# A change to a kernel

A Trainium2 kernel in raw Bass. Each change is traced through the code before it is run; then its result is given, and at the end why.

## The kernel

This version passes the check below. Parts that the changes do not touch are left out, as marked.

~~~python
from contextlib import ExitStack
import numpy as np
import concourse.bass as bass
from concourse import mybir
F32 = mybir.dt.float32
F32R = mybir.dt.float32r
BF16 = mybir.dt.bfloat16
F16 = mybir.dt.float16
FP8 = mybir.dt.float8e4
I32 = mybir.dt.int32
U32 = mybir.dt.uint32
ALU = mybir.AluOpType
ACT = mybir.ActivationFunctionType
AX = mybir.AxisListType
P = 128
NT = 8
D = 256
EPS = 1e-5
MAGIC = 12582912.0
HALF = 1536.0
MAGIC_HALF = MAGIC + 0x6600
FAR = -float(2.0 ** 100)
# ... lines 23 to 29 stand in the diff
SC6 = float(np.float32(1.0) / np.sqrt(np.float32(192)))
WN = (("w1", 1408, 704 * 256), ("w3", 1408, 704 * 256), ("w2", 1536, 704 * 256), ("g2", 2048, 1 << 18),
      ("v2", 2048, 1 << 18), ("o2", 2048, 1 << 18))
class Count:
    def __init__(self, sem, base):
        self.sem, self.base = sem, base
    def at(self, n):
        return self.sem, self.base + n
class Signals:
    def __init__(self, nc, ctx):
        self.nc, self.ctx = nc, ctx
        self.sems, self.value = {}, {}
# ... lines 42 to 50 left out
class Room:
    def __init__(self, nc, at):
        self.nc, self.at = nc, at
    def __call__(self, name, shape, dt=F32):
# ... lines 55 to 57 left out
        n *= {F32: 4, F32R: 4, I32: 4, U32: 4, BF16: 2, FP8: 1}[dt]
        t = self.nc.alloc_sbuf_tensor_at(name, shape, dt, offset=self.at)
        self.at += (n + 31) // 32 * 32
        assert self.at <= self.nc.sbuf_usable_end
        return t
# ... lines 63 to 69 stand in the diff
    m.buf_out = nc.dram_tensor("rows_out", [NONE, D], F32, kind="Internal").ap()
    m.buf_bias = nc.dram_tensor("bias_parts", [3, 2048], BF16, kind="Internal").ap()
    a = Room(nc, (nc.sbuf_base + 31) // 32 * 32)
    m.X = a("X", [P, NT, D])
    hn = a.at
    m.HN = a("HN", [P, NT, D])
    m.ident, m.ones, m.before = [a(n, [P, P]) for n in ("ident", "ones", "before")]
    m.identb = a("identb", [P, P], BF16)
# ... lines 78 to 84 stand in the diff
    m.ids, m.seg = a("ids", [P, NT], I32), a("seg", [P, NT], I32)
    m.ge, m.em = a("ge", [P, 3, NT]), a("em", [P, 4, NT])
# ... lines 87 to 90 left out
    m.gw, m.rw = a("gw", [P, 6]), a("rw", [P, 6])
# ... lines 92 to 169 left out
    a.at = al.at
# ... lines 171 to 174 left out
    m.iota = a("iota", [P, 256])
    a = Room(nc, max(a.at, rest + 129312))
    seventh = a.at
    m.cosa = a("cosa", [P, 2, 256])
    m.sint = a("sint", [P, 256])
    top = a.at
# ... lines 181 to 203 left out
        both(m.w7f, m.w7l, a, e)
    assert a.at <= after_turned + 16384
# ... lines 206 to 219 stand in the diff
    assert a.at <= rest
    a = Room(nc, sixth)
    m.w7h.append(a("w7h3", [P, 640], F32R))
# ... lines 223 to 229 stand in the diff
        both(m.w7f, m.w7l, a, FIRST + e)
    m.sg7 = [a(f"sg7{i}", [96, 512]) for i in range(3)]
# ... lines 232 to 243 stand in the diff
    a = Room(nc, rest + NW * 5120 + 18 * 2048)
    m.rw7 += [a(f"rw7{i}", [P, 8, D]) for i in range(6, NT)]
    assert a.at <= seventh
def ffn_memory(a, ax, ag, al, tag, hid, bias):
# ... lines 248 to 256 left out
    if bias:
# ... lines 258 to 261 left out
    T.matmul(out, lh, rh, start=first, stop=False, **kw)
    T.matmul(out, lh, rl, start=False, stop=False, **kw)
    return T.matmul(out, ll, rh, start=False, stop=last, **kw)
# ... lines 265 to 275 stand in the diff
        V, m = self.nc.vector, self.m
        V.wait_ge(*x)
        V.bn_stats(m.st[:, t, :], m.X[:, t, :]).then_inc(self.bn.sem, 1)
        V.wait_ge(*self.bn.at(t + 1))
        V.bn_aggr(m.mv[:, t, :], m.st[:, t, :]).then_inc(self.mv.sem, 1)
    def vector_var(self, g):
        V, m = self.nc.vector, self.m
        p = slice(2 * g, 2 * g + 2)
        V.wait_ge(*self.mv.at(2 * g + 2))
        V.tensor_scalar(m.ve[:, p], m.mv[:, p, 1], EPS, self.width, ALU.add, ALU.mult).then_inc(self.var.sem, 1)
    def gpsimd_rstd(self, g):
        G, m = self.nc.gpsimd, self.m
        p = slice(2 * g, 2 * g + 2)
        G.wait_ge(*self.var.at(g + 1))
        G.tensor_tensor(m.rs[:, p], m.ve[:, p], m.neghalf[:], ALU.pow).then_inc(self.rstd.sem, 1)
    def vector_apply(self, g):
        V, m = self.nc.vector, self.m
        V.wait_ge(*self.rstd.at(g + 1))
# ... lines 294 to 299 stand in the diff
        if g >= 2:
            T.wait_ge(*self.htl.at(g - 1))
        for c in range(2):
            for j in range(2):
                i = T.transpose(m.B[g % 2][:, c * 256 + j * 128:c * 256 + j * 128 + 128],
                                m.HN[:, 2 * g + j, c * 128:c * 128 + 128], m.ident[:])
        i.then_inc(self.tr.sem, 1)
    def scalar_high(self, g):
        A, m = self.nc.scalar, self.m
# ... lines 309 to 312 left out
        V, m = self.nc.vector, self.m
# ... lines 314 to 342 left out
def begin(nc, io, m, sig):
# ... lines 344 to 349 left out
    def sync():
        S = nc.sync
        for g in range(4):
            S.dma_start(m.X[:, 2 * g:2 * g + 2, :], io["x"][:, 2 * g:2 * g + 2, :]).then_inc(m.ld_x[g].sem, 16)
# ... lines 354 to 363 left out
        for e in range(FIRST, LAST, 8):
            n = min(8, LAST - e)
            S.dma_start(m.buf_in[e * CAP:(e + n) * CAP, :].rearrange("(p r) n -> p r n", r=2 * n),
                        m.zt[0:96, :].unsqueeze(1).to_broadcast([96, 2 * n, ROW])).then_inc(m.zeroed.sem, 16)
    def gpsimd():
        G, c = nc.gpsimd, m.const
        G.memset(m.ident[:], 0.0).then_inc(c.sem, 1)
        G.wait_ge(*c.at(1))
        G.affine_select(out=m.ident[:], in_=m.ident[:], compare_op=ALU.not_equal, fill=1.0, base=0,
# ... lines 373 to 380 stand in the diff
        G.affine_select(out=m.before[:], in_=m.ones[:], compare_op=ALU.is_ge, fill=0.0, base=-1,
                        pattern=[[1, P]], channel_multiplier=-1).then_inc(c.sem, 1)
        G.tensor_copy(m.identb[:], m.ident[:]).then_inc(c.sem, 1)
        G.wait_ge(*c.at(10))
    return {"sync": sync, "gpsimd": gpsimd}
def l0x(nc, io, m, sig):
    T, V, A, G, B = nc.tensor, nc.vector, nc.scalar, nc.gpsimd, m.B
    norm = m.norm = Norm(nc, m, sig)
    x = m.x = sig("x", 32)
    done = m.xfinal = lambda t: x.at(16 * (t // 4) + 12 + t % 4 + 1)
    nxt = m.next_norm = Norm(nc, m, sig)
# ... lines 392 to 521 left out
def l0f(nc, io, m, sig):
    T, V, A, G, S, B = nc.tensor, nc.vector, nc.scalar, nc.gpsimd, nc.sync, m.B
# ... lines 524 to 528 left out
    nxt = m.next_norm = Norm(nc, m, sig, False, width=32.0)
# ... lines 530 to 561 left out
        for bank, wt in ((bg, gwv), (bu, uwv)):
# ... lines 563 to 593 left out
    def scalar():
        A.wait_ge(*m.ld_scale.at(48))
        A.wait_ge(*m.ld_ctx.at(16))
        for k in range(12):
            A.wait_ge(*up.at(k + 1))
            A.activation(m.sg0[k % 2][:], B[2 + 2 * (k % 2)][:], ACT.Silu,
                         scale=m.gs[:, k % 6:k % 6 + 1]).then_inc(gate.sem, 1)
# ... lines 601 to 662 left out
def l1x(nc, io, m, sig):
    T, V, A, G, S, B = nc.tensor, nc.vector, nc.scalar, nc.gpsimd, nc.sync, m.B
# ... lines 665 to 667 left out
    nxt = m.next_norm = Norm(nc, m, sig, False)
    hsh, hsl = sig("normed_hi", NT), sig("normed_lo", NT)
    sc, nm, ex, tr = [sig(n, 32) for n in ("scores", "neg_max", "exps", "probs_T")]
# ... lines 671 to 688 left out
        S.dma_start(m.iota[:], io["iota"].partition_broadcast(P)).then_inc(m.tabld.sem, 16)
# ... lines 690 to 795 left out
    def scalar():
        ffn = m.ahead[704]
        for k in range(20):
# ... lines 799 to 816 left out
            for i in heads:
                n = 2 * (k % 3) + i % 2
                A.wait_ge(*nm.at(2 * k + i % 2 + 1))
                for mc in range(2):
                    a = A.activation(m.p2[n][:, mc, :], B[2 * (k % 2) + i % 2][:, mc * 256:mc * 256 + 256], ACT.Exp,
                                     bias=m.nm2[n][:, mc:mc + 1], accum_out=m.su2[t % 2][:, mc, i:i + 1])
# ... lines 823 to 830 left out
    def vector():
        ffn = m.ahead[704]
        for k in range(20):
# ... lines 834 to 846 left out
            if k >= 5 and k % 2:
# ... lines 848 to 851 left out
                V.tensor_tensor(m.at2[t % 2][:], B[6][:, 0:256], m.rb2[t % 2][:], ALU.mult).then_inc(att.sem, 1)
# ... lines 853 to 870 left out
    def gpsimd_bias():
# ... lines 872 to 874 left out
        for i in range(2):
            G.tensor_scalar(m.bc[0][:, i, :], m.bc[0][:, i, :], m.rw[:, 3 + i:4 + i], 1.0, ALU.mult,
                            ALU.mult).then_inc(bsplit.sem, 1)
# ... lines 878 to 884 left out
    def gpsimd():
        for k in range(20):
# ... lines 887 to 895 left out
            if k >= 5 and k % 2:
                t = k // 2 - 2
                G.wait_ge(*att.at(t + 1))
                G.tensor_tensor(m.X[:, t, :], m.at2[t % 2][:], m.X[:, t, :], ALU.add).then_inc(x.sem, 1)
# ... lines 900 to 907 left out
def bitffn(nc, io, m, sig, f, hid, names, kidx, missing, bias, beside):
    T, V, A, G, S, B = nc.tensor, nc.vector, nc.scalar, nc.gpsimd, nc.sync, m.B
    nh, nk = hid // 2, (hid + 127) // 128
# ... lines 911 to 917 stand in the diff
    mx, mc, rc, dg, du = [sig(n, 4) for n in ("x_max", "x_clip", "x_recip", "x_gate_scale", "x_up_scale")]
    xq, xt, xqt, dm = [sig(n, NT) for n in ("x_quant", "x_quant_T", "x_quant_T_sbuf", "down")]
    hmx, hmc, hrc, dh, hq, ht, hqt = [sig(n, NT) for n in (
        "h_max", "h_clip", "h_recip", "h_scale", "h_quant", "h_quant_T", "h_quant_T_sbuf")]
    up, gate, hd = [sig(n, 2 * NT) for n in ("up", "gate", "hid_p" if bias else "hid")]
    if bias:
# ... lines 924 to 946 left out
    def tensor_turn_x(t):
# ... lines 948 to 958 left out
        xl = low_half(f.xf[t % 3][:], D)
        for c in range(2):
            i = T.transpose(pb[:, c * 128:c * 128 + 128], xl[:, c * 128:c * 128 + 128], m.identb[:])
        i.then_inc(xt.sem, 1)
# ... lines 963 to 1003 left out
    def scalar_turned_x(t):
        A.wait_ge(*xt.at(t + 1))
        A.activation(f.xqt[t % 2][:].rearrange("p c n -> p (c n)"), B[0][:].bitcast(F16)[:, 0:256], ACT.Copy,
                     bias=-HALF).then_inc(xqt.sem, 1)
        if bias:
            A.copy(f.xr[t % 2][0:9, :], B[0][:].bitcast(BF16)[0:9, 256:384]).then_inc(xr.sem, 1)
    def scalar_turned_h(t):
# ... lines 1011 to 1013 left out
        a = A.activation(f.hqt[t % 2][:, 0:full, :].rearrange("p c n -> p (c n)"), pb[:, 0:full * 128], ACT.Copy,
                         bias=-HALF)
# ... lines 1016 to 1018 left out
    def scalar_round_x(t):
# ... lines 1020 to 1022 left out
        A.activation(f.xf[t % 3][:], m.HN[:, t, :], ACT.Copy, scale=f.rc[:, t:t + 1],
                     bias=MAGIC_HALF).then_inc(xq.sem, 1)
    def scalar_round_h(t):
        A.wait_ge(*hrc.at(t + 1))
        A.activation(f.h[t % 3][:], f.h[t % 3][:], ACT.Copy, scale=f.hrc[:, t:t + 1],
                     bias=MAGIC_HALF).then_inc(hq.sem, 1)
# ... lines 1029 to 1044 left out
    def vector_max_h(t):
        w = slice(t, t + 1)
        V.wait_ge(*hd.at(2 * t + 2))
        V.tensor_reduce(f.hmx[:, w], f.h[t % 3][:], AX.X, ALU.max, apply_absolute_value=True).then_inc(hmx.sem, 1)
        V.wait_ge(*hmx.at(t + 1))
        V.tensor_scalar(f.hmc[:, w], f.hmx[:, w], EPS, 1.0 / 127.0, ALU.max, ALU.mult).then_inc(hmc.sem, 1)
        V.wait_ge(*hmc.at(t + 1))
        V.reciprocal(f.hrc[:, w], f.hmc[:, w]).then_inc(hrc.sem, 1)
    def vector_up(t):
# ... lines 1054 to 1057 left out
        for c2 in range(2):
            w = slice(c2 * nh, c2 * nh + nh)
            V.wait_ge(*gate.at(2 * t + c2 + 1))
            V.scalar_tensor_tensor(f.h[t % 3][:, w], B[3 + 2 * c2][:, 0:nh], f.du[:, t:t + 1], f.sg[c2][:], ALU.mult,
                                   ALU.mult).then_inc(hd.sem, 1)
    def vector_max_x(t):
        w, p = slice(t, t + 2), t // 2
        V.wait_ge(*norm.hn.at(t + 2))
        V.tensor_reduce(f.mx[:, w], m.HN[:, w, :], AX.X, ALU.max, apply_absolute_value=True).then_inc(mx.sem, 1)
        V.wait_ge(*mx.at(p + 1))
        V.tensor_scalar(f.mc[:, w], f.mx[:, w], EPS, 1.0 / 127.0, ALU.max, ALU.mult).then_inc(mc.sem, 1)
        V.wait_ge(*mc.at(p + 1))
        V.reciprocal(f.rc[:, w], f.mc[:, w]).then_inc(rc.sem, 1)
    def vector_add(t):
# ... lines 1072 to 1075 left out
        V.scalar_tensor_tensor(m.X[:, t, :], B[7][:, 0:D], f.dh[:, t:t + 1], m.X[:, t, :], ALU.mult,
                               ALU.add).then_inc(x.sem, 1)
    def vector():
# ... lines 1079 to 1082 left out
        for k in range(3, NT + 5):
# ... lines 1084 to 1087 left out
            if k == 4:
                norm.vector_apply(3)
# ... lines 1090 to 1092 left out
                nxt.vector_stats(k - 6, done(k - 6))
            if k in (7, 9, 11):
# ... lines 1095 to 1102 stand in the diff
                vector_add(k - 5)
    def gpsimd_scales(t):
# ... lines 1105 to 1108 left out
        G.tensor_scalar(f.dg[:, w], f.mc[:, w], m.gw[:, kidx[0]:kidx[0] + 1], 1.0, ALU.mult, ALU.mult).then_inc(dg.sem, 1)
        G.tensor_scalar(f.du[:, w], f.mc[:, w], m.gw[:, kidx[1]:kidx[1] + 1], 1.0, ALU.mult, ALU.mult).then_inc(du.sem, 1)
        if bias:
            G.wait_ge(*rc.at(p + 1))
            for i, r in enumerate((f.rc, f.r1, f.r2)):
                G.tensor_copy(f.r9[:, w, 3 * i:3 * i + 3], r[:, w].unsqueeze(2).to_broadcast([P, 2, 3])).then_inc(
# ... lines 1115 to 1120 left out
    def gpsimd_scale_h(t):
        w = slice(t, t + 1)
        G.wait_ge(*hmc.at(t + 1))
        G.tensor_scalar(f.dh[:, w], f.hmc[:, w], m.gw[:, kidx[2]:kidx[2] + 1], 1.0, ALU.mult, ALU.mult).then_inc(dh.sem, 1)
    def gpsimd_bias(t):
        G.tensor_tensor(m.X[:, t, :], m.X[:, t, :], m.bb[:], ALU.add).then_inc(xb.sem, 1)
    def gpsimd():
        norm.gpsimd_rstd(3)
        if bias:
            G.wait_ge(*m.biasld.at(48))
        for k in range(3, NT + 5):
# ... lines 1132 to 1134 left out
                gpsimd_scale_h(k - 3)
            if bias and k < NT + 3:
# ... lines 1137 to 1142 stand in the diff
    ahead.vector_max_x, ahead.gpsimd_scales = vector_max_x, gpsimd_scales
    parts = {"tensor": tensor, "scalar": scalar, "vector": vector, "gpsimd": gpsimd}
    if bias:
        parts["sync"] = sync
    return parts
def l2x(nc, io, m, sig):
    T, V, A, G, S, B = nc.tensor, nc.vector, nc.scalar, nc.gpsimd, nc.sync, m.B
    norm, prev = m.next_norm, m.xfinal
    x = m.x = sig("x", NT)
    done = m.xfinal = lambda t: x.at(t + 1)
    nxt = m.next_norm = Norm(nc, m, sig, False)
    pj, pjh, pjl = sig("qkv", 12), sig("qkv_hi", 12), sig("qkv_lo", 12)
    sc, nm, bi, ex, ri, tr = [sig(n, NT) for n in ("scores", "neg_max", "exp_bias", "exps", "recip", "probs_T")]
# ... lines 1156 to 1350 left out
    A, G = nc.scalar, nc.gpsimd
# ... lines 1352 to 1364 left out
def keys(nc, io, m, sig):
    T, V, A, G, S, B = nc.tensor, nc.vector, nc.scalar, nc.gpsimd, nc.sync, m.B
# ... lines 1367 to 1369 left out
    rope, turned, added, roph = [sig(n, c) for n, c in (
        ("rope_keys", 4), ("rope_turned", 4), ("rope_added", 2), ("rope_hi", 4))]
    m.keys_done = sig("keys", 4)
    unit, rows, m.rows_done = sig("ident_fp32r", 1), sig("value_rows", 1), sig("value_rows_sbuf", 1)
# ... lines 1374 to 1424 left out
    def scalar(k):
# ... lines 1426 to 1428 left out
        if 11 <= k < 13:
            for t in range(4 * k - 44, 4 * k - 40):
                A.activation(m.nm6[:, t, :], m.iota[:], ACT.Square,
                             bias=m.segf[:, t:t + 1]).then_inc(square.sem, 1)
# ... lines 1433 to 1480 left out
    T, V, A, G, B = nc.tensor, nc.vector, nc.scalar, nc.gpsimd, m.B
# ... lines 1482 to 1576 left out
def l3x(nc, io, m, sig):
    T, V, A, G, B = nc.tensor, nc.vector, nc.scalar, nc.gpsimd, m.B
# ... lines 1579 to 1581 left out
    m.next_norm = Norm(nc, m, sig, rows=m.row7[:, :, 0:D])
# ... lines 1583 to 1587 left out
    sc, mn, ex, ri, tr, pt = [sig(n, 64) for n in ("scores", "masked", "exps", "recip", "probs_T", "probs_T_sbuf")]
# ... lines 1589 to 1596 left out
        S = nc.sync
# ... lines 1598 to 1604 left out
    def tensor_query(k):
# ... lines 1606 to 1613 left out
        if k >= 14:
            g, ago = routing(2 * k - 1)
# ... lines 1616 to 1675 left out
    def tensor():
        for k in range(74):
# ... lines 1678 to 1687 left out
            if k >= 26:
                g, ago = routing(k)
# ... lines 1690 to 1697 left out
    def scalar():
        for k in range(74):
# ... lines 1700 to 1705 left out
            if 3 <= k < 67:
                k2 = k - 3
                A.wait_ge(*mn.at(k2 + 1))
                for s in range(2):
                    a = A.activation(m.p6[k2 % 5][:, s, :], m.sc6[k2 % 3][:, s, :], ACT.Exp,
                                     bias=m.mn6[k2 % 5][:, s:s + 1], scale=-1.0,
# ... lines 1712 to 1721 left out
            if k >= 26:
                g, ago = routing(k)
# ... lines 1724 to 1731 left out
    def vector():
        V.wait_ge(*m.window.at(1))
        for k in range(74):
            if k >= 26:
                g, ago = routing(k)
# ... lines 1737 to 1745 left out
            if 4 <= k < 68:
                j = (k - 4) % 5
                V.wait_ge(*ex.at(k - 3))
                V.reciprocal(m.ri6[j][:], m.su6[j][:]).then_inc(ri.sem, 1)
# ... lines 1750 to 1759 left out
            if k < 64 and k % 2 == 0:
                q, j = k // 2, k // 2 % 2
                V.wait_ge(*qp.at(q + 1))
                V.tensor_tensor(m.qs[j][:], B[1][:, 0:256], m.sint[:], ALU.mult).then_inc(qs.sem, 1)
                V.tensor_tensor(m.qf[j][:], B[0][:].rearrange("p (s n) -> p s n", s=2), m.cosa[:],
                                ALU.mult).then_inc(qf.sem, 1)
# ... lines 1766 to 1774 left out
            if k >= 26:
                g, ago = routing(k)
                if ago == 1:
# ... lines 1778 to 1786 stand in the diff
            if k >= 10 and k % 2 and (k - 10) // 2 % 8 == 7:
                g = (k - 10) // 16
                V.wait_ge(*y.at(8 * g + 8))
                for q in range(2):
                    t = 2 * g + q
                    V.tensor_tensor(m.X[:, t, :], B[7][:, q * 256:q * 256 + 256], m.X[:, t, :],
                                    ALU.add).then_inc(x.sem, 1)
    def gpsimd():
        r.gpsimd_small()
        for k in range(74):
            if 4 <= k < 68:
                j = (k - 4) % 5
                G.wait_ge(*ri.at(k - 3))
                for s in range(2):
                    i = G.tensor_scalar(m.p6[j][:, s, :], m.p6[j][:, s, :], m.ri6[j][:, s:s + 1], 1.0, ALU.mult,
                                        ALU.mult)
# ... lines 1803 to 1816 stand in the diff
        self.nc, self.io, self.m = nc, io, m
        self.ld = [sig(f"load{s}", 16 * (E7 // 8)) for s in range(8)]
        self.hi = sig("w7_hi", E7)
        self.lo_v, self.lo_g = sig("w7_lo_v", E7 - FIRST), sig("w7_lo_g", FIRST)
    def slot(self, e):
        return e if e < FIRST else FIRST + (e - FIRST) % NW
# ... lines 1823 to 1831 left out
        S, m = self.nc.sync, self.m
# ... lines 1833 to 1836 left out
        A, m = self.nc.scalar, self.m
# ... lines 1838 to 1840 left out
        V = self.nc.vector
# ... lines 1842 to 1845 left out
        G = self.nc.gpsimd
# ... lines 1847 to 1849 left out
class Router:
    def __init__(self, nc, io, m, sig):
        self.nc, self.io, self.m = nc, io, m
        self.norm = m.next_norm
        self.rld, self.bld = sig("load10", 16), sig("load11", 16)
        self.small, self.ht32, self.lg, self.lo, self.m8, self.mr, self.mk = [sig(n, c) for n, c in (
            ("ones_bf16", 2), ("normed_T_f32", 4), ("logits", 4), ("logits_sbuf", 4), ("top8", 8), ("replaced", 8),
            ("chosen", 4))]
        self.cnt, self.sl, self.s8, self.si = [sig(n, c) for n, c in (
# ... lines 1859 to 1866 stand in the diff
        S.dma_start(m.base7[:], self.io["base"]).then_inc(self.bld.sem, 16)
    def gpsimd_small(self):
# ... lines 1869 to 1874 stand in the diff
        self.norm.vector_var(g)
    def tensor_turn(self, g, bank):
        T, m = self.nc.tensor, self.m
        T.wait_ge(*self.norm.hn.at(2 * g + 2))
        for c in range(2):
            for j in range(2):
                i = T.transpose(bank[:, c * 256 + j * 128:c * 256 + j * 128 + 128],
                                m.row7[:, 2 * g + j, c * 128:c * 128 + 128], m.ident[:])
        i.then_inc(self.norm.tr.sem, 1)
    def scalar_turned(self, g, bank):
        A, m = self.nc.scalar, self.m
# ... lines 1886 to 1889 left out
        A, m = self.nc.scalar, self.m
# ... lines 1891 to 1894 left out
        V, m = self.nc.vector, self.m
# ... lines 1896 to 1900 left out
        T, m = self.nc.tensor, self.m
# ... lines 1902 to 1910 left out
    def vector_mask(self, g, bank):
        V, m, p = self.nc.vector, self.m, slice(2 * g, 2 * g + 2)
        V.wait_ge(*self.lg.at(g + 1))
        V.tensor_copy(m.lo7[:, p, :], bank[:, 0:128].rearrange("p (m n) -> p m n", m=2)).then_inc(self.lo.sem, 1)
        V.wait_ge(*self.lo.at(g + 1))
        for t in (2 * g, 2 * g + 1):
# ... lines 1917 to 1933 stand in the diff
            T.wait_ge(*self.bld.at(16))
            T.wait_ge(*self.small.at(2))
        T.wait_ge(*self.mk.at(g + 1))
        T.matmul(bank[:, 0:128], m.ones[0:1, :], m.base7[0:1, :], start=True, stop=False)
        for t in (2 * g, 2 * g + 1):
            o = bank[:, t % 2 * 64:t % 2 * 64 + 64]
            for q in range(t):
                T.matmul(o, m.oneb[:], m.mk7[:, q * 64:q * 64 + 64], start=False, stop=False)
# ... lines 1942 to 1944 left out
        T, m = self.nc.tensor, self.m
# ... lines 1946 to 1950 left out
    def vector_slots(self, g, bank):
        V, m, p = self.nc.vector, self.m, slice(2 * g, 2 * g + 2)
        V.wait_ge(*self.cnt.at(g + 1))
        V.tensor_tensor(m.sl7[:, p, :].rearrange("p m n -> p (m n)"), bank[:, 0:128],
                        m.mk7[:, 128 * g:128 * g + 128], ALU.mult).then_inc(self.sl.sem, 1)
        V.wait_ge(*self.sl.at(g + 1))
        for t in (2 * g, 2 * g + 1):
            V.max(m.s87[:, t, :], m.sl7[:, t, :]).then_inc(self.s8.sem, 1)
        V.wait_ge(*self.s8.at(2 * g + 2))
        V.tensor_scalar(m.si7[:, p, :], m.s87[:, p, :], -1.0, None, ALU.add).then_inc(self.si.sem, 1)
    def gpsimd_scatter(self, g, i):
        G, m = self.nc.gpsimd, self.m
# ... lines 1963 to 1990 stand in the diff
        V, m = self.nc.vector, self.m
        V.wait_ge(*self.total.at(1))
        V.reduce_max(m.top7[:], bank[0:1, 0:64], AX.X).then_inc(self.top.sem, 1)
        V.wait_ge(*self.top.at(1))
        V.tensor_scalar(m.fit7[:], m.top7[:], float(CAP), None, ALU.is_le).then_inc(m.fit.sem, 1)
class Dense:
    def __init__(self, nc, m, sig, runs, others=0):
        self.nc, self.m = nc, m
        self.up, self.gate, self.hid, self.hidh, self.hidl = [sig(n, runs + others) for n in (
            "up", "gate", "hid", "hid_hi", "hid_lo")]
        self.down = sig("down", 2 * runs + others)
# ... lines 2002 to 2005 left out
    def tensor_up(self, i, e, n, part, at=None):
        T, m = self.nc.tensor, self.m
# ... lines 2008 to 2018 left out
        A, m, n = self.nc.scalar, self.m, i % 2
# ... lines 2020 to 2023 left out
    def vector(self, i, at):
        V, m, n = self.nc.vector, self.m, i % 2
        V.wait_ge(*self.gate.at(at + 1))
        V.tensor_tensor(m.h7[n][:], m.B[self.up_banks(i)[1]][0:96, :], m.sg7[n][:], ALU.mult).then_inc(self.hid.sem, 1)
# ... lines 2028 to 2030 left out
        T, m, n = self.nc.tensor, self.m, i % 2
# ... lines 2032 to 2042 left out
        V, m = self.nc.vector, self.m
# ... lines 2044 to 2051 left out
def head(nc, io, m, sig):
    T, V, A, G, S, B = nc.tensor, nc.vector, nc.scalar, nc.gpsimd, nc.sync, m.B
# ... lines 2054 to 2103 left out
    def vector():
        r.vector_stats(3, prev)
        r.norm.vector_apply(3)
        for i in range(nd + 1):
# ... lines 2108 to 2111 left out
            if i == 0:
                r.vector_mask(3, bank)
# ... lines 2114 to 2122 stand in the diff
                dense.vector_add(q, e, n, 2 * q, x, lambda t: 4 * (q - 1) + t % 4 + 1 if e else 0)
            if i >= 3:
                w7.vector_low(FIRST + i - 3)
        for e in range(FIRST + nd - 2, FIRST + 8):
# ... lines 2127 to 2133 stand in the diff
    return {"tensor": tensor, "scalar": scalar, "vector": vector, "gpsimd": gpsimd, "sync": sync}
def few(nc, io, m, sig):
# ... lines 2136 to 2146 stand in the diff
    n_v, n_t = NT - len(by_tensor), len(by_tensor)
    red, x, out = sig("rows_sum", 3 * n_v), sig("x", 4 * nl + n_v), sig("st_out", 16 * NT)
# ... lines 2149 to 2153 left out
    def rows(buf, e):
        return buf[e * CAP:e * CAP + CAP, :].rearrange("(p r) n -> p r n", r=2)
    def part(s):
        n = s % 6
        return n // 2, slice(n % 2 * 256, n % 2 * 256 + CAP)
    def sync():
# ... lines 2160 to 2169 stand in the diff
                w7.sync_load(e)
        for y in range(NY):
            S.wait_ge(*ysc[y].at(32 * -(-(ns - y) // NY)))
# ... lines 2173 to 2175 left out
        for t in range(NT):
            S.wait_ge(*(xs.at(rank(t) + 1) if t in by_tensor else x.at(4 * nl + rank(t) + 1)))
# ... lines 2178 to 2190 stand in the diff
        wh, wl = w7.high(e), w7.low(e)
        T.wait_ge(*w7.low_done(e))
        T.wait_ge(*xl.at(s + 1))
# ... lines 2194 to 2201 left out
    def tensor_down(s):
# ... lines 2203 to 2206 left out
        if s >= 2:
            T.wait_ge(*ye.at(s - 1))
# ... lines 2209 to 2234 left out
    def tensor_sum(t):
# ... lines 2236 to 2241 left out
        T.matmul(B[6][:, 0:D], m.ident[:], m.X[:, t, :], start=False, stop=True).then_inc(summed.sem, 1)
    def scalar_gate(s):
        n, w = part(s)
        A.wait_ge(*up.at(s + 1))
        A.activation(m.sg7[s % 3][:, 0:CAP], B[2 + s % 2][0:96, 0:CAP], ACT.Silu).then_inc(gate.sem, 1)
    def scalar_turn(s):
        A.wait_ge(*xt.at(s + 1))
# ... lines 2249 to 2260 stand in the diff
        A.wait_ge(*hid.at(s + 1))
        A.copy(m.h7h[n][:, w], m.h7[n][:, w]).then_inc(hidh.sem, 1)
    def scalar():
        for k in range(ns + 11):
            if 7 <= k < ns + 7:
                scalar_gate(k - 7)
            if 4 <= k < ns + 4:
# ... lines 2268 to 2277 left out
        for t in by_tensor:
            A.wait_ge(*summed.at(rank(t) + 1))
            A.copy(m.X[:, t, :], B[6][:, 0:D]).then_inc(xs.sem, 1)
    def vector_turn(s):
        V.wait_ge(*xh.at(s + 1))
        V.tensor_tensor(m.x7l[s % 3][:], B[s % 2][:, 0:2 * CAP].rearrange("p (c n) -> p c n", c=2),
                        m.x7h[s % 3][:].bitcast(F32), ALU.subtract).then_inc(xl.sem, 1)
    def vector_low(s):
# ... lines 2286 to 2296 stand in the diff
        V.tensor_tensor(m.h7[n][:, w], B[2 + s % 2][0:96, CAP:2 * CAP], m.sg7[s % 3][:, 0:CAP],
                        ALU.mult).then_inc(hid.sem, 1)
    def vector_sum(t):
        r, n = m.rw7[t], 3 * rank(t)
        V.wait_ge(*rld[t].at(16))
        V.tensor_tensor(r[:, 0:4, :], r[:, 0:4, :], r[:, 4:8, :], ALU.add).then_inc(red.sem, 1)
        V.wait_ge(*red.at(n + 1))
        V.tensor_tensor(r[:, 0:2, :], r[:, 0:2, :], r[:, 2:4, :], ALU.add).then_inc(red.sem, 1)
        V.wait_ge(*red.at(n + 2))
        V.tensor_tensor(r[:, 0, :], r[:, 0, :], r[:, 1, :], ALU.add).then_inc(red.sem, 1)
    def vector():
        V.wait_ge(*prev.at(8 * FIRST))
        for k in range(ns + 9):
            if 5 <= k < ns + 5:
# ... lines 2311 to 2318 stand in the diff
            if 7 <= k < ns + 7:
                vector_gated(k - 7)
        for k in range(nl + 1):
            if k < nl:
                dense.vector(k, ns + k)
# ... lines 2324 to 2326 left out
        for t in range(NT):
# ... lines 2328 to 2332 left out
            V.tensor_tensor(m.X[:, t, :], m.X[:, t, :], m.rw7[t][:, 0, :], ALU.add).then_inc(x.sem, 1)
# ... lines 2334 to 2339 stand in the diff
                    out=m.buf_out, out_offset=bass.IndirectOffsetOnAxis(ap=m.di7[:, s, r:r + 1], axis=0),
                    in_=m.ye7[s % NY][:, r, :], in_offset=None, bounds_check=NONE - 1,
                    oob_is_err=False).then_inc(ysc[s % NY].sem, 16)
    return {"tensor": tensor, "scalar": scalar, "vector": vector, "gpsimd": gpsimd, "sync": sync}
def every(nc, io, m, sig):
    T, V, A, G, S = nc.tensor, nc.vector, nc.scalar, nc.gpsimd, nc.sync
# ... lines 2346 to 2349 left out
    def sync():
        for e in range(FIRST + NW, E7):
            S.wait_ge(*dense.down.at(4 * (e - NW - FIRST) + 4))
            w7.sync_load(e)
        S.wait_ge(*m.scattered.at(16 * 64))
        for t in range(NT):
            S.wait_ge(*x.at(4 * (runs - 2 + t // 4) + t % 4 + 1))
            S.dma_start(io["out"][:, t, :], m.X[:, t, :]).then_inc(out.sem, 16)
# ... lines 2358 to 2388 left out
    m, sig = Mem(), Signals(nc, ctx)
# ... lines 2390 to 2407 left out
    sig.value = {name: value.get(name, 0) for name in sig.sems}
# ... lines 2409 to 2422 left out
def layouts(i):
    a = {k: np.asarray(v) for k, v in i.items()}
    def rows(m, n=None):
        k = m.shape[0] // P
        return m.reshape(k, P, m.shape[1]).transpose(1, 0, 2).reshape(P, k * m.shape[1])
# ... lines 2428 to 2463 left out
    z["base"] = np.tile(np.arange(E7, dtype=np.float32) * CAP + 1, 2)[None]
# ... lines 2465 to 2467 left out
def kernel(**inputs):
# ... lines 2469 to 2472 left out
    for name, v in layouts(inputs).items():
        arrays[f"in_{name}"] = v
        io[name] = nc.dram_tensor(f"in_{name}", v.shape, mybir.dt.from_np(v.dtype), kind="ExternalInput").ap()
    io["out"] = nc.dram_tensor("out_0", (P, NT, D), F32, kind="ExternalOutput").ap()
# ... lines 2477 to 2480 left out
~~~

## The check

Each version is built for the chip and then run in the instruction-level simulator with its race detector on. The run must end, and the outputs must be finite and agree with the reference within bounds. A version can fail by a data race, a semaphore race, a deadlock, NaN or inf, wrong values, a read of memory that it has not written, or a refusal by the build. The simulator fills memory that was never written with NaN and refuses most reads of bytes that still belong to an earlier tile.

## Change 1, to the kernel above

~~~diff
--- before.py
+++ after.py
@@ -23,7 +23,8 @@
 E7 = 64
 CAP = 192
 FIRST, LAST = 4, 62
-ROW = D + 2 * E7
+ROW = 288
+S8, W8, BASE = D, D + 8, D + 16
 NONE = 8 * 1024
 RSC = float(1.0 / np.sqrt(np.float32(32)))
 SC4 = 1.0 / 16.0
@@ -63,7 +64,7 @@
 def both(whole, low, a, e):
     whole.append(Room(a.nc, a.at)(f"w7f{e}", [P, 640]))
     low.append(a(f"w7l{e}", [P, 640], F32R))
-NW, NX, NY = 12, 8, 4
+NW, NX, LOADS, NY = 12, 12, 8, 4
 def memory(nc, ctx, m):
     m.B = [ctx.enter_context(nc.psum_tensor(f"bank{i}", [P, 512], F32)) for i in range(8)]
     m.buf_in = nc.dram_tensor("slots_in", [E7 * CAP + 1024, ROW], F32, kind="Internal").ap()
@@ -78,7 +79,7 @@
     m.neghalf = a("neghalf", [P, 2])
     m.st = a("st", [P, NT, 6])
     m.mv = a("mv", [P, NT, 2])
-    m.ve, m.rs, m.idf, m.segf = [a(n, [P, NT]) for n in ("ve", "rs", "idf", "segf")]
+    m.ve, m.rs, m.sh, m.idf, m.segf = [a(n, [P, NT]) for n in ("ve", "rs", "sh", "idf", "segf")]
     m.zt = a("zt", [P, ROW])
     m.place = a("place", [P, NT])
     m.placei = a("placei", [P, NT], I32)
@@ -206,14 +207,16 @@
     a = Room(nc, ternary)
     m.hT32 = Room(nc, hn)("hT32", [P, 2, 1024])
     m.row7 = a("row7", [P, NT, ROW])
-    m.wt7 = m.row7[:, :, D:D + E7]
+    m.wt7 = a("wt7", [P, NT, E7])
     m.rg = a("rg", [P, 2, 64])
     m.base7 = a("base7", [1, 128])
     m.lo7 = a("lo7", [P, NT, 64])
     m.mk7 = a("mk7", [P, NT * 64], BF16)
     m.oneb, m.beforeb = a("oneb", [P, P], BF16), a("beforeb", [P, P], BF16)
     m.sl7 = a("sl7", [P, NT, 64])
-    m.m87, m.s87 = [a(n, [P, NT, 8]) for n in ("m87", "s87")]
+    m.m87, m.s87 = a("m87", [P, NT, 8]), m.row7[:, :, S8:W8]
+    m.my7i, m.my7 = [a(n, [96, LAST - FIRST, 2], dt) for n, dt in (("my7i", I32), ("my7", F32))]
+    m.rank7i, m.rank7 = [a(n, [96, 8], dt) for n, dt in (("rank7i", I32), ("rank7", F32))]
     m.si7 = a("si7", [P, NT, 8], U32)
     m.ng7, m.sm7, m.r7 = [a(n, [P, NT]) for n in ("ng7", "sm7", "r7")]
     m.top7, m.fit7 = a("top7", [1, 1]), a("fit7", [1, 1], I32)
@@ -223,7 +226,8 @@
     both(m.w7f, m.w7l, a, 3)
     assert a.at <= seventh
     a = Room(nc, top)
-    m.ex7, m.mr7 = a("ex7", [P, NT, 64]), a("mr7", [P, NT, 64])
+    m.ex7, m.mr7 = a("ex7", [P, 4, 64]), a("mr7", [P, 4, 64])
+    m.eq7 = [a(f"eq7{i}", [P, 8, E7]) for i in range(2)]
     a = Room(nc, rest)
     for e in range(NW):
         m.w7h.append(a(f"w7h{FIRST + e}", [P, 640], F32R))
@@ -232,12 +236,14 @@
     m.h7 = [a(f"h7{i}", [96, 512]) for i in range(3)]
     m.h7h, m.h7l = [[a(f"h7{n}{i}", [96, 512], F32R) for i in range(3)] for n in "hl"]
     assert a.at == rest + NW * 5120 + 12 * 2048
-    m.xe7 = [a(f"xe7{i}", [96, 2, ROW]) for i in range(NX)]
+    m.xe7 = a("xe7", [96, NX, 2, ROW])
     m.x7h, m.x7l = [[a(f"x7{n}{i}", [P, 2, CAP], F32R) for i in range(3)] for n in "hl"]
     m.ye7 = [a(f"ye7{i}", [96, 2, D]) for i in range(NY)]
-    m.wv7 = a("wv7", [96, LAST - FIRST, 2])
+    m.wd7 = a("wd7", [96, 2, LAST - FIRST, 2])
+    m.own7 = [a(f"own7{i}", [96, 8, 8]) for i in range(2)]
+    m.pick7 = [a(f"pick7{i}", [96, 2, 8, 8]) for i in range(2)]
     m.di7 = a("di7", [96, LAST - FIRST, 2], U32)
-    assert a.at <= seventh
+    assert a.at <= top + 4096
     a = Room(nc, rest)
     m.rw7 = [a(f"rw7{i}", [P, 8, D]) for i in range(6)]
     assert a.at <= rest + 10 * 5120
@@ -265,11 +271,11 @@
 def low_half(a, n):
     return a.bitcast(BF16).rearrange("p (n two) -> p n two", two=2)[:, 0:n, 0]
 class Norm:
-    def __init__(self, nc, m, sig, turned=True, rows=None, width=1.0):
+    def __init__(self, nc, m, sig, turned=True, rows=None, width=1.0, shifted=0):
         self.nc, self.m, self.width = nc, m, width
         self.rows = m.HN if rows is None else rows
         self.bn, self.mv, self.hn = sig("bn", NT), sig("meanvar", NT), sig("normed", NT)
-        self.var, self.rstd = sig("var", 4), sig("rstd", 4)
+        self.var, self.rstd, self.shift = sig("var", 4), sig("rstd", 4), sig("shift", shifted)
         if turned:
             self.tr, self.hth, self.htl = sig("normed_T", 4), sig("normed_T_hi", 4), sig("normed_T_lo", 4)
     def vector_stats(self, t, x):
@@ -294,6 +300,16 @@
         for t in (2 * g, 2 * g + 1):
             V.tensor_scalar(self.rows[:, t, :], m.X[:, t, :], m.mv[:, t, 0:1], m.rs[:, t:t + 1],
                             ALU.subtract, ALU.mult).then_inc(self.hn.sem, 1)
+    def gpsimd_apply(self, g):
+        G, m = self.nc.gpsimd, self.m
+        for t in (2 * g, 2 * g + 1):
+            G.wait_ge(*self.rstd.at(g + 1))
+            G.tensor_scalar(m.sh[:, t:t + 1], m.mv[:, t, 0:1], m.rs[:, t:t + 1], -1.0, ALU.mult,
+                            ALU.mult).then_inc(self.shift.sem, 1)
+        for t in (2 * g, 2 * g + 1):
+            G.wait_ge(*self.shift.at(t + 1))
+            G.tensor_scalar(self.rows[:, t, :], m.X[:, t, :], m.rs[:, t:t + 1], m.sh[:, t:t + 1], ALU.mult,
+                            ALU.add).then_inc(self.hn.sem, 1)
     def tensor_turn(self, g):
         T, m = self.nc.tensor, self.m
         T.wait_ge(*self.hn.at(2 * g + 2))
@@ -373,8 +389,8 @@
                         pattern=[[-1, P]], channel_multiplier=1).then_inc(c.sem, 1)
         G.memset(m.neghalf[:], -0.5).then_inc(c.sem, 1)
         G.memset(m.ones[:], 1.0).then_inc(c.sem, 1)
-        G.memset(m.zt[:, 0:D + E7], 0.0).then_inc(c.sem, 1)
-        G.memset(m.zt[:, D + E7:ROW], float(NONE)).then_inc(c.sem, 1)
+        G.memset(m.zt[:, 0:BASE], 0.0).then_inc(c.sem, 1)
+        G.memset(m.zt[:, BASE:ROW], float(NONE)).then_inc(c.sem, 1)
         G.iota(m.placei[:], pattern=[[1024, NT]], base=-1, channel_multiplier=8).then_inc(c.sem, 1)
         G.wait_ge(*c.at(7))
         G.tensor_copy(m.place[:], m.placei[:]).then_inc(c.sem, 1)
@@ -911,7 +927,7 @@
     norm, prev = m.next_norm, m.xfinal
     x = m.x_of[hid] = sig("x", NT)
     done = m.xfinal = lambda t: x.at(t + 1)
-    nxt = m.next_norm = Norm(nc, m, sig)
+    nxt = m.next_norm = Norm(nc, m, sig, shifted=6)
     wg = m.QW[names[0]][:].rearrange("p (c m) -> p c m", c=2)
     wu = m.QW[names[1]][:].rearrange("p (c m) -> p c m", c=2)
     wd = m.QW[names[2]][:].rearrange("p (c m) -> p c m", m=D)
@@ -1095,8 +1111,6 @@
                 nxt.vector_var((k - 7) // 2)
             if k in (10, 12):
                 nxt.vector_low((k - 10) // 2)
-            if k in (8, 10, 12):
-                nxt.vector_apply((k - 8) // 2)
             if k < NT + 2:
                 vector_up(k - 2)
             if k >= 5:
@@ -1137,6 +1151,7 @@
                 gpsimd_bias(k - 3)
             if k in (7, 9, 11):
                 nxt.gpsimd_rstd((k - 7) // 2)
+                nxt.gpsimd_apply((k - 7) // 2)
             beside["gpsimd"](k)
     ahead.tensor_turn_x, ahead.tensor_up = tensor_turn_x, tensor_up
     ahead.scalar_round_x, ahead.scalar_turned_x, ahead.scalar_gate = scalar_round_x, scalar_turned_x, scalar_gate
@@ -1778,9 +1793,11 @@
                     r.vector_stats(g, done)
                 if ago == 2:
                     r.norm.vector_apply(g)
-                if ago == 8:
-                    r.vector_places(g)
-                if ago == 9:
+                if ago in (9, 11):
+                    r.vector_own(2 * g + (ago - 9) // 2)
+                if ago in (10, 12):
+                    r.vector_row_weights(2 * g + (ago - 10) // 2)
+                if ago == 14:
                     r.vector_weights(g)
                 if ago == 13:
                     r.vector_low(g)
@@ -1803,14 +1820,16 @@
                 i.then_inc(pn.sem, 1)
             if k in (13, 17, 21, 25):
                 w7.gpsimd_low(k // 4 - 3)
+            if k == 24:
+                r.gpsimd_places()
             if k >= 26:
                 g, ago = routing(k)
                 if ago == 1:
                     r.norm.gpsimd_rstd(g)
-                if ago >= 10:
-                    r.gpsimd_scatter(g, ago - 10)
+                if ago >= 11:
+                    r.gpsimd_scatter(g, ago - 11)
                 elif g:
-                    r.gpsimd_scatter(g - 1, ago + 6)
+                    r.gpsimd_scatter(g - 1, ago + 5)
     return {"tensor": tensor, "scalar": scalar, "vector": vector, "gpsimd": gpsimd, "sync": sync}
 class Weights:
     def __init__(self, nc, io, m, sig):
@@ -1859,8 +1878,9 @@
             ("counts", 4), ("slots", 4), ("slots8", 8), ("slot_ids", 4))]
         self.total, self.top, m.fit = sig("totals", 1), sig("largest", 1), sig("fit", 1)
         m.scattered = sig("scattered", 16 * 64)
-        self.ng, self.ex, self.wt = sig("neg_top", 4), sig("exps_router", 8), sig("router_weights", 20)
-        self.places = sig("places", 8)
+        self.ng, self.ex, self.wt = sig("neg_top", 4), sig("exps_router", 8), sig("router_weights", 12)
+        self.rw = sig("row_weights", 48)
+        self.places = sig("places", 5)
     def sync(self):
         S, m = self.nc.sync, self.m
         S.dma_start(m.rg[:], self.io["rg"]).then_inc(self.rld.sem, 16)
@@ -1869,6 +1889,16 @@
         G, m = self.nc.gpsimd, self.m
         G.tensor_copy(m.oneb[:], m.ones[:]).then_inc(self.small.sem, 1)
         G.tensor_copy(m.beforeb[:], m.before[:]).then_inc(self.small.sem, 1)
+    def gpsimd_places(self):
+        G, m, c = self.nc.gpsimd, self.m, self.places
+        G.tensor_copy(m.row7[:, :, BASE:ROW], m.place[:].unsqueeze(2).to_broadcast([P, NT, ROW - BASE])).then_inc(
+            c.sem, 1)
+        G.iota(m.my7i[:], pattern=[[CAP, LAST - FIRST], [1, 2]], base=FIRST * CAP + 1,
+               channel_multiplier=2).then_inc(c.sem, 1)
+        G.iota(m.rank7i[:], pattern=[[1, 8]], base=1, channel_multiplier=0).then_inc(c.sem, 1)
+        G.wait_ge(*c.at(3))
+        G.tensor_copy(m.my7[:], m.my7i[:]).then_inc(c.sem, 1)
+        G.tensor_copy(m.rank7[:], m.rank7i[:]).then_inc(c.sem, 1)
     def vector_stats(self, g, x):
         for t in (2 * g, 2 * g + 1):
             self.norm.vector_stats(t, x(t))
@@ -1917,17 +1947,11 @@
             V.max(m.m87[:, t, :], m.lo7[:, t, :]).then_inc(self.m8.sem, 1)
         V.wait_ge(*self.m8.at(2 * g + 2))
         for t in (2 * g, 2 * g + 1):
-            V.match_replace(m.mr7[:, t, :], m.m87[:, t, :], m.lo7[:, t, :], -3.0e38).then_inc(self.mr.sem, 1)
+            V.match_replace(m.mr7[:, t % 4, :], m.m87[:, t, :], m.lo7[:, t, :], -3.0e38).then_inc(self.mr.sem, 1)
         V.wait_ge(*self.mr.at(2 * g + 2))
-        V.tensor_tensor(m.mk7[:, 128 * g:128 * g + 128].rearrange("p (m n) -> p m n", m=2), m.mr7[:, p, :],
+        V.tensor_tensor(m.mk7[:, 128 * g:128 * g + 128].rearrange("p (m n) -> p m n", m=2), m.mr7[:, 2 * (g % 2):2 * (g % 2) + 2, :],
                         m.lo7[:, p, :], ALU.is_lt).then_inc(self.mk.sem, 1)
         V.tensor_scalar(m.ng7[:, p], m.m87[:, p, 0], -1.0, None, ALU.mult).then_inc(self.ng.sem, 1)
-    def vector_places(self, g):
-        V, m = self.nc.vector, self.m
-        V.wait_ge(*self.mk.at(g + 1))
-        for t in (2 * g, 2 * g + 1):
-            V.tensor_tensor_scan(m.row7[:, t, D + E7:ROW], m.ones[:, 0:E7], m.mk7[:, t * 64:t * 64 + 64],
-                                 m.place[:, t:t + 1], ALU.mult, ALU.add).then_inc(self.places.sem, 1)
     def tensor_count(self, g, bank):
         T, m = self.nc.tensor, self.m
         if g == 0:
@@ -1963,28 +1987,47 @@
         t, j = 2 * g + i // 8, i % 8
         if i == 0:
             G.wait_ge(*self.si.at(g + 1))
-            G.wait_ge(*self.places.at(2 * g + 2))
-            G.wait_ge(*self.wt.at(5 * g + 5))
             if g == 0:
+                G.wait_ge(*self.places.at(5))
                 G.wait_ge(*m.zeroed.at(16 * 8))
+        if j == 0:
+            G.wait_ge(*self.rw.at(6 * t + 6))
         G.indirect_dma_start(out=m.buf_in, out_offset=bass.IndirectOffsetOnAxis(ap=m.si7[:, t, j:j + 1], axis=0),
                              in_=m.row7[:, t, :], in_offset=None).then_inc(m.scattered.sem, 16)
     def scalar_exps(self, g):
         A, m = self.nc.scalar, self.m
         A.wait_ge(*self.ng.at(g + 1))
         for t in (2 * g, 2 * g + 1):
-            A.activation(m.ex7[:, t, :], m.lo7[:, t, :], ACT.Exp, bias=m.ng7[:, t:t + 1]).then_inc(self.ex.sem, 1)
+            A.activation(m.ex7[:, t % 4, :], m.lo7[:, t, :], ACT.Exp, bias=m.ng7[:, t:t + 1]).then_inc(self.ex.sem, 1)
+    def vector_own(self, t):
+        V, m = self.nc.vector, self.m
+        eq = m.eq7[t % 2]
+        if t % 2 == 0:
+            V.wait_ge(*self.ex.at(t + 2))
+        V.wait_ge(*self.s8.at(t + 1))
+        V.tensor_tensor(eq[:], m.sl7[:, t, :].unsqueeze(1).to_broadcast([P, 8, E7]),
+                        m.s87[:, t, :].unsqueeze(2).to_broadcast([P, 8, E7]), ALU.is_equal).then_inc(self.rw.sem, 1)
+        V.wait_ge(*self.rw.at(6 * t + 1))
+        V.tensor_tensor(eq[:], eq[:], m.ex7[:, t % 4, :].unsqueeze(1).to_broadcast([P, 8, E7]),
+                        ALU.mult).then_inc(self.rw.sem, 1)
+    def vector_row_weights(self, t):
+        V, m = self.nc.vector, self.m
+        w = m.row7[:, t, W8:BASE]
+        V.wait_ge(*self.rw.at(6 * t + 2))
+        V.reduce_sum(w, m.eq7[t % 2][:], AX.X).then_inc(self.rw.sem, 1)
+        V.wait_ge(*self.rw.at(6 * t + 3))
+        V.reduce_sum(m.sm7[:, t:t + 1], w, AX.X).then_inc(self.rw.sem, 1)
+        V.wait_ge(*self.rw.at(6 * t + 4))
+        V.reciprocal(m.r7[:, t:t + 1], m.sm7[:, t:t + 1]).then_inc(self.rw.sem, 1)
+        V.wait_ge(*self.rw.at(6 * t + 5))
+        V.tensor_scalar(w, w, m.r7[:, t:t + 1], None, ALU.mult).then_inc(self.rw.sem, 1)
     def vector_weights(self, g):
         V, m, p = self.nc.vector, self.m, slice(2 * g, 2 * g + 2)
-        V.wait_ge(*self.ex.at(2 * g + 2))
-        V.tensor_tensor(m.wt7[:, p, :], m.ex7[:, p, :],
+        V.tensor_tensor(m.wt7[:, p, :], m.ex7[:, 2 * (g % 2):2 * (g % 2) + 2, :],
                         m.mk7[:, 128 * g:128 * g + 128].rearrange("p (m n) -> p m n", m=2),
                         ALU.mult).then_inc(self.wt.sem, 1)
-        V.wait_ge(*self.wt.at(5 * g + 1))
-        V.reduce_sum(m.sm7[:, p], m.wt7[:, p, :], AX.X).then_inc(self.wt.sem, 1)
-        V.wait_ge(*self.wt.at(5 * g + 2))
-        V.reciprocal(m.r7[:, p], m.sm7[:, p]).then_inc(self.wt.sem, 1)
-        V.wait_ge(*self.wt.at(5 * g + 3))
+        V.wait_ge(*self.wt.at(3 * g + 1))
+        V.wait_ge(*self.rw.at(12 * g + 11))
         for t in (2 * g, 2 * g + 1):
             V.tensor_scalar(m.wt7[:, t, :], m.wt7[:, t, :], m.r7[:, t:t + 1], None, ALU.mult).then_inc(self.wt.sem, 1)
     def vector_fit(self, bank):
@@ -2114,9 +2157,13 @@
             if i == 2:
                 r.vector_low(3)
                 r.vector_fit(bank)
-            if i == 1:
-                r.vector_places(3)
+            if i in (1, 2):
+                r.vector_own(5 + i)
+                r.vector_row_weights(5 + i)
+            if i == 3:
                 r.vector_weights(3)
+            if i == FIRST + 1:
+                V.wait_ge(*r.wt.at(12))
             if i >= 1:
                 q = i - 1
                 e, n = of(q)
@@ -2127,7 +2174,7 @@
             w7.vector_low(e)
     def gpsimd():
         r.norm.gpsimd_rstd(3)
-        for i in range(7, 16):
+        for i in range(6, 16):
             r.gpsimd_scatter(2, i)
         for i in range(16):
             r.gpsimd_scatter(3, i)
@@ -2136,11 +2183,13 @@
     T, V, A, G, S, B = nc.tensor, nc.vector, nc.scalar, nc.gpsimd, nc.sync, m.B
     w7, prev, last = m.weights, m.x, m.xlast
     ns, nl = LAST - FIRST, 2 * (E7 - LAST)
+    batches = -(-ns // 4)
     dense = Dense(nc, m, sig, nl, ns)
     up, gate, hid, hidh, hidl, down = dense.up, dense.gate, dense.hid, dense.hidh, dense.hidl, dense.down
-    xld = [sig(f"load{8 + s}" if s < 4 else f"ld_rows{s}", 16 * -(-ns // NX)) for s in range(NX)]
-    xt, xh, xl, meta, ye = [sig(n, c) for n, c in (
-        ("normed_T", ns), ("normed_T_hi", ns), ("normed_T_lo", ns), ("row_meta", 2 * ns), ("rows_out_sbuf", ns))]
+    xld = [sig(f"load{8 + s}" if s < 4 else f"ld_rows{s}", 16 * -(-ns // LOADS)) for s in range(LOADS)]
+    xt, xh, xl, ye = [sig(n, c) for n, c in (
+        ("normed_T", ns), ("normed_T_hi", ns), ("normed_T_lo", ns), ("rows_out_sbuf", ns))]
+    meta = sig("row_meta", 5 * batches)
     ysc = [sig(f"placed{y}", 32 * -(-ns // NY)) for y in range(NY)]
     rld = [sig(f"load{t}", 16) for t in range(NT)]
     by_tensor = (2, 5)
@@ -2160,10 +2209,11 @@
         S.wait_ge(*m.scattered.at(16 * 64))
         for k in range(ns + 2):
             if k < ns:
-                if k >= NX:
-                    S.wait_ge(*xt.at(k - NX + 1))
-                    S.wait_ge(*meta.at(2 * (k - NX + 1)))
-                S.dma_start(m.xe7[k % NX][:], rows(m.buf_in, FIRST + k)).then_inc(xld[k % NX].sem, 16)
+                if k >= LOADS:
+                    S.wait_ge(*xt.at(k - LOADS + 1))
+                if k >= NX and k % 4 == 0:
+                    S.wait_ge(*meta.at(5 * (k - NX) // 4 + 5))
+                S.dma_start(m.xe7[:, k % NX], rows(m.buf_in, FIRST + k)).then_inc(xld[k % LOADS].sem, 16)
             e = FIRST + 1 + k
             if FIRST + NW <= e < E7:
                 S.wait_ge(*down.at(e - NW - FIRST + 1))
@@ -2178,13 +2228,13 @@
             S.dma_start(io["out"][:, t, :], m.X[:, t, :]).then_inc(out.sem, 16)
         S.wait_ge(*out.at(16 * NT))
     def tensor_turn(s):
-        T.wait_ge(*xld[s % NX].at(16 * (s // NX + 1)))
+        T.wait_ge(*xld[s % LOADS].at(16 * (s // LOADS + 1)))
         if s >= 2:
             T.wait_ge(*xl.at(s - 1))
         for c in range(2):
             for r in range(2):
                 i = T.transpose(B[s % 2][:, c * CAP + r * 96:c * CAP + r * 96 + 96],
-                                m.xe7[s % NX][:, r, c * 128:c * 128 + 128], m.ident[0:96, 0:96])
+                                m.xe7[:, s % NX, r, c * 128:c * 128 + 128], m.ident[0:96, 0:96])
         i.then_inc(xt.sem, 1)
     def tensor_up(s):
         e = FIRST + s
@@ -2249,12 +2299,12 @@
         A.copy(m.x7h[s % 3][:], B[s % 2][:, 0:2 * CAP].rearrange("p (c n) -> p c n", c=2)).then_inc(xh.sem, 1)
     def scalar_out(s):
         A.wait_ge(*down.at(s + 1))
-        A.wait_ge(*meta.at(2 * s + 2))
+        A.wait_ge(*meta.at(5 * (s // 4) + 4))
         if s >= NY:
             A.wait_ge(*ysc[s % NY].at(32 * (s // NY)))
         for r in range(2):
             i = A.activation(m.ye7[s % NY][:, r, :], B[4 + s % 2][0:96, r * 256:r * 256 + 256], ACT.Copy,
-                             scale=m.wv7[:, s, r:r + 1])
+                             scale=m.wd7[:, 0, s, r:r + 1])
         i.then_inc(ye.sem, 1)
     def scalar_hidden(s):
         n, w = part(s)
@@ -2286,11 +2336,31 @@
         n, w = part(s)
         V.wait_ge(*hidh.at(s + 1))
         V.tensor_tensor(m.h7l[n][:, w], m.h7[n][:, w], m.h7h[n][:, w].bitcast(F32), ALU.subtract).then_inc(hidl.sem, 1)
-    def vector_meta(s):
-        e = FIRST + s
-        V.wait_ge(*xld[s % NX].at(16 * (s // NX + 1)))
-        V.tensor_copy(m.wv7[:, s, :], m.xe7[s % NX][:, :, D + e]).then_inc(meta.sem, 1)
-        V.tensor_copy(m.di7[:, s, :], m.xe7[s % NX][:, :, D + E7 + e]).then_inc(meta.sem, 1)
+    def vector_meta(n):
+        b, step = divmod(n, 4)
+        n = min(4, ns - 4 * b)
+        at = slice(4 * b % NX, 4 * b % NX + n)
+        o = m.own7[b % 2][:, 0:2 * n, :]
+        v = m.pick7[b % 2][:, :, 0:2 * n, :]
+        if step == 0:
+            V.wait_ge(*xt.at(4 * b + n))
+            V.tensor_tensor(o, m.xe7[:, at, :, S8:W8].rearrange("p e r j -> p (e r) j"),
+                            m.my7[:, 4 * b:4 * b + n, :].rearrange("p e r -> p (e r)").unsqueeze(2).to_broadcast(
+                                [96, 2 * n, 8]), ALU.is_equal).then_inc(meta.sem, 1)
+        if step == 1:
+            V.wait_ge(*meta.at(5 * b + 1))
+            V.tensor_tensor(v[:, 0], o, m.xe7[:, at, :, W8:BASE].rearrange("p e r j -> p (e r) j"),
+                            ALU.mult).then_inc(meta.sem, 1)
+            V.tensor_tensor(v[:, 1], o, m.rank7[:].unsqueeze(1).to_broadcast([96, 2 * n, 8]),
+                            ALU.mult).then_inc(meta.sem, 1)
+        if step == 2:
+            V.wait_ge(*meta.at(5 * b + 3))
+            V.reduce_sum(m.wd7[:, :, 4 * b:4 * b + n, :].rearrange("p k e r -> p k (e r)"), v, AX.X).then_inc(
+                meta.sem, 1)
+        if step == 3:
+            V.wait_ge(*meta.at(5 * b + 4))
+            V.tensor_tensor(m.di7[:, 4 * b:4 * b + n, :], m.wd7[:, 1, 4 * b:4 * b + n, :], m.xe7[:, at, :, BASE],
+                            ALU.add).then_inc(meta.sem, 1)
     def vector_gated(s):
         n, w = part(s)
         V.wait_ge(*gate.at(s + 1))
@@ -2311,8 +2381,8 @@
                 vector_turn(k - 5)
             if k >= 9:
                 vector_low(k - 9)
-            if 4 <= k < ns + 4:
-                vector_meta(k - 4)
+            if 7 <= k < 7 + 4 * batches:
+                vector_meta(k - 7)
             e = FIRST + k - 4
             if FIRST + 8 <= e < E7:
                 w7.vector_low(e)
@@ -2334,6 +2404,8 @@
     def gpsimd():
         G.wait_ge(*m.cleared.at(16 * 8))
         for s in range(ns):
+            if s % 4 == 0:
+                G.wait_ge(*meta.at(5 * (s // 4) + 5))
             G.wait_ge(*ye.at(s + 1))
             for r in range(2):
                 G.indirect_dma_start(
~~~

### Trace

1. Hunks in order.
- `ROW` 384 to 288; `S8, W8, BASE` = 256, 264, 272.
- `NX` 8 to 12, new `LOADS` = 8.
- New `m.sh`; `m.wt7` its own tile; `m.s87` becomes `row7[:, :, 256:264]`; new `my7i, my7, rank7i, rank7`.
- `ex7`, `mr7` shrink to 4 rows; new `eq7`.
- `xe7` one tensor; `wd7, own7, pick7`; assert moved to `top + 4096`.
- `Norm`: signal `shift`, new `gpsimd_apply`.
- `zt` memsets split at `BASE`.
- `bitffn`: `shifted=6`; `vector_apply` for groups 0 to 2 removed, `gpsimd_apply` added.
- `l3x`: `vector_own`, `vector_row_weights`, weights at ago 14; `gpsimd_places` at k 24; scatter one step later.
- `Router`: `wt` 12, `rw` 48, `places` 5; `t % 4` indexing; scatter waits.
- `head`: own and row weights at i 1, 2; weights at 3; wait `wt.at(12)`; scatter from 6.
- `few`: `batches`, `meta`, load waits, batched `vector_meta`, GpSimd wait.

2. `gpsimd_apply`. It follows `gpsimd_rstd` and waits `rstd.at(g + 1)`, which through `var`, `mv` and `bn` orders `m.X` and `m.mv`. `m.sh` is written, then read after `shift.at(t + 1)`; 3 groups give 6 increments. x·rs − mean·rs is the same normalisation. All operands are SBUF. The rows are `m.HN[:, t]`, last read by `scalar_round_x(t)`; `done(t)` lies downstream of that read through the up and down chain. The removed `vector_apply` took only the `rstd` wait with it.

3. Can `hn` be met by the wrong engine? Tiles 0 to 5 now increment from GpSimd, tiles 6, 7 from `vector_apply(3)` on VectorE. That call waits `rstd.at(4)`. `gpsimd_rstd(3)` is issued in the next stage, after `gpsimd_apply(2)` on the Pool queue. The Trainium skill (GPSIMD Engine Reference) says each core takes its instructions in turn and an instruction completes when all eight cores are done, while warning that one core may start ahead of another. Completion of `rstd` number 4 therefore needs every core past the earlier writes, so counts 7 and 8 follow count 6. A wait `hn.at(6)` is met by tile 5 alone.

4. Scatter indices in `l3x`. ago 11 to 15 give i 0 to 4; `elif g` with ago 0 to 10 gives i 5 to 15 of g − 1. k ends at 73 = 26 + 47, so g = 2 reaches ago 15, i = 4, and `range(6, 16)` would skip i = 5. The passing code has the same offset: `ago - 10` and `range(7, 16)`. If `routing` were `divmod(k - 26, 16)` the old last i would be 5 and 6 would be skipped, so it is not that. The old pair is consistent when the last trip of g = 2 issues i = 6: either ago 16 under `ago >= 10`, or g = 3, ago 0 under `ago + 6`. Both become i = 5 after the change, matching `range(6, 16)`. The total stays 64, as `scattered.at(16 * 64)` needs. `routing` itself is left out.

5. `rw` counts. Vector order for g: own(2g) at ago 9, rows(2g) at 10, own(2g+1) at 11, rows(2g+1) at 12; 2 + 4 per tile gives 6t+1 to 6t+6, 48 in all. In `head`, i = 1 does tile 6, i = 2 tile 7. `vector_own` waits `s8.at(t + 1)`, incremented on VectorE by `vector_slots`; its position is left out, but the scatter used to start at ago 10 behind `si`, and it waited there for the Vector. In `head` the place of `vector_slots(3)` relative to i = 1 is also left out; the hunk inserts after the omitted lines.

6. Scatter waits. `si.at(g + 1)` covers `s87` in `row7`; `rw.at(6 * t + 6)` at j = 0 covers the weights for t = 2g (i 0) and 2g+1 (i 8); `places.at(5)` covers columns 272 to 288. Every column of `row7[:, t]` has a writer. `m.place` is written in `begin` before `c.at(10)` on the same queue.

7. Reuse with `t % 4` and `t % 2`. `eq7[t % 2]` rewritten by own(t+2): its reader, count 6t+3, was waited for in rows(t). `mr7` of group g+2 against the `mk` op of g: `vector_slots(g)` waits `cnt`, which follows `mk`. `ex7` of group g+2 is written by ScalarE after `ng.at(g + 3)`; VectorE had waited `wt.at(3 * g + 1)` before that. `vector_weights` lost its `ex` wait; own(2g) waited `ex.at(t + 2)` earlier on the same engine. `r7` of tile 2g+1 is count 12g+11, exactly the wait.

8. `wt7` readers. `dense.vector_add(q, ...)` runs from i = 1; the new wait sits at i = 5, q = 4. With q = 0 to 3 as the first token half of experts or tiles 0 to 3, and tiles 6, 7 weighted at i = 3, the result hangs on `of(q)`, left out. The lambda `4 * (q - 1) + t % 4 + 1 if e else 0` chains consecutive q on the same tiles, which fits q 0 to 3 as e 0 to 3 on one half and q = 4 as the first run on tiles 4 to 7.

9. Space. Growth after `12 * 2048`: old `xe7` 8 × 3072 = 24576, new 12 × 2304 = 27648; `wd7` 928, `own7` 512, `pick7` 1024, `di7` 480. From rest: 61440 + 24576 + 27648 + 9216 + 8192 + 928 + 512 + 1024 + 480 = 134016. With `seventh` at least rest + 129312, `top + 4096` is at least 129312 + 3072 + 4096 = 136480; the assert holds. The overlap past `seventh` is 4704 bytes: the tail of `ye7`, `wd7`, `own7`, `pick7`, `di7` cover `cosa`, `sint`, `ex7` and part of `mr7`. `few` VectorE first waits `prev.at(8 * FIRST)`, after all routing; `ye7` writes follow `meta`. `ex7 + mr7 + eq7` is 6144 against 4096, checked against `sbuf_usable_end`, whose margin cannot be formed. The `ternary` room: `row7` saves 3072, additions 2048 + 2 × 480 + 64 − 256 = 2816.

10. `xe7` reuse. batches = 15, `meta` 75. Load k = 12 waits `5 * 0 // 4 + 5` = 5, batch 0 finished, which read slots 0 to 3 after `xt.at(4)`. k = 16: 20 // 4 + 5 = 10. k = 56: 220 // 4 + 5 = 60, batch 11, slots 8 to 11, and 56 % 12 = 8. `xld[k % 8]` is reused only after `xt.at(k - 7)`, so one DMA per semaphore is in flight. `xt.at(4b + n)` implies the loads landed, since TensorE waited on them.

11. Deadlock? Batch b starts at Vector k = 7+4b and needs turn 4b+3, which needs `xl.at(4b + 2)`, from `vector_turn(4b + 1)` at k = 4b+6, earlier. It ends at k = 4b+10 and frees load 4b+12, needed by VectorE at k = 4b+17. The last step is k = 66, the last of `range(67)`. `scalar_out(4b)` needs count 5b+4, issued at k = 4b+9; its position on ScalarE is left out.

12. Meta hazards and values. `own7`, `pick7` of batch b+2 are rewritten after waits 5b+3 and 5b+4. `my7` = e·192 + 2p + r + 1 equals the `s87` value of the slot. Destination = place + rank 1 to 8, with place = 1024t + 8p − 1, so unique. Empty rows: `s87` 0 never matches, weight 0, index `NONE` dropped by `bounds_check`. Last batch n = 2, slots 8, 9. `di7` is waited by GpSimd at 5b+5. In `vector_own`, while no expert gets more than `CAP` tokens the eight `s87` values are distinct and non-zero, so each picks one expert.

13. No fault shows in the printed lines. The riskiest new access is the reload of `xe7` slots, closed by `S.wait_ge(*meta.at(5 * (k - NX) // 4 + 5))`. Remaining risk lies in omitted ordering and the room at `top`. The version is expected to pass.

Verdict before the run: it passes the check (chance of passing: 66 in 100).

### Result

The version passed the check. It also gave the right result on a Trainium2 chip.

## Why change 1 passed

A near version read memory that it had not written, or went out of bounds:

~~~text
RuntimeError: Attempt to read data for sbuf tensor row7_310 (id: 267) accessed memory that's potentially conflicting with
  - q_w1_81 (line 60, 
~~~

From that version to this one:

~~~diff
--- before.py
+++ after.py
@@ -1892,5 +1892,6 @@
     def gpsimd_places(self):
         G, m, c = self.nc.gpsimd, self.m, self.places
-        G.tensor_copy(m.row7[:, :, BASE], m.place[:]).then_inc(c.sem, 1)
+        G.tensor_copy(m.row7[:, :, BASE:ROW], m.place[:].unsqueeze(2).to_broadcast([P, NT, ROW - BASE])).then_inc(
+            c.sem, 1)
         G.iota(m.my7i[:], pattern=[[CAP, LAST - FIRST], [1, 2]], base=FIRST * CAP + 1,
                channel_multiplier=2).then_inc(c.sem, 1)
~~~

The weak place is the new row layout. `ROW = 288`, but only columns 0 to 272 carry data: rows `0:D`, `S8:W8`, `W8:BASE` and the place at `BASE` = 272. `gpsimd_scatter` still sends the whole row, `in_=m.row7[:, t, :]`. The message shows that `row7` shares bytes with the earlier tensor `q_w1`.

The rule comes from the message and the check: most reads of bytes that still belong to an earlier tile are refused, whether or not the values are used later.

The near version wrote `m.row7[:, :, BASE]` alone, so the 15 columns 273 to 287 stayed with earlier tensors, `q_w1_81` among them. The message names no instruction; the reader is likely the scatter DMA. This version writes `m.row7[:, :, BASE:ROW]` from `m.place` broadcast to `[P, NT, ROW - BASE]`, 16 columns, and the first scatter waits `places.at(5)`, all five increments of `gpsimd_places`. Before the change, `wt7` and the scan of `vector_places` filled every column past `D`, so the same DMA line was safe.

The printed readers of `xe7` use no column above `BASE`, so the stale columns would likely do no harm on a chip (not run). This version was also right on the chip.

The trace in hindsight. The forecast was right. Step 6 decided it: `places.at(5)` covers columns 272 to 288 and every column of `row7[:, t]` has a writer. Step 13 ranked the `xe7` reload as riskiest and did not single out this padding.

Step 4 guessed `routing`, dropped that guess and argued from `range(7, 16)`. Steps 5, 8 and 11 rested on left-out lines: the place of `vector_slots`, `of(q)` and the position of `scalar_out`. Step 9 could not form the margin for 6144 bytes at `top`. The pass settles these for the check: the build fits, no deadlock arises, and the values agree.

To carry over. When a row layout is repacked or padded and a DMA still moves the whole row from a tensor laid over an earlier one, list the writer of every column, padding included. Then find the wait that orders each writer before the first DMA.
